# A change to a kernel

A Trainium2 kernel in raw Bass. Each change is traced through the code before it is run; then its result is given, and at the end why.

## The inputs

The reference program's inputs, by name, type and shape:

~~~text
L0_attn_x: float32 [1, 2048, 256]
L0_attn_Wqkv: float32 [256, 768]
L0_attn_Wlr: float32 [256, 12]
L0_attn_Wm: float32 [256, 4]
L0_attn_bm: float32 [4]
L0_attn_Ws: float32 [256, 4]
L0_attn_bs: float32 [4]
L0_attn_Wo: float32 [256, 256]
L0_attn_w0: float32 [4, 64, 64]
L0_attn_w1: float32 [4, 64, 64]
L0_attn_w2: float32 [4, 64, 64]
L0_attn_o_norm_g: float32 [64]
L0_attn_qk_scale: float32 [256, 2]
L0_attn_qk_offset: float32 [256, 2]
L0_ffn_gate_w: float32 [32, 256]
L0_ffn_gate_bias: float32 [32]
L0_ffn_fc1_w: float32 [128, 256]
L0_ffn_fc2_w: float32 [256, 128]
L0_ffn_w1: float32 [32, 128, 128]
L0_ffn_w2: float32 [32, 128, 128]
L0_ffn_shared_up_w: float32 [512, 256]
L0_ffn_shared_down_w: float32 [256, 512]
~~~

## The kernel

This version passes the check below. Parts that the changes do not touch are left out, as marked.

~~~python
import math
from contextlib import ExitStack
import concourse.bass as bass
from concourse import mybir
ALU = mybir.AluOpType
ACT = mybir.ActivationFunctionType
F32 = mybir.dt.float32
I32 = mybir.dt.int32
U32 = mybir.dt.uint32
AX_X = mybir.AxisListType.X
P = 128
D = 256
KT = D // P
HD = 64
NH = 4
G = 2
AHD = 128
NAH = D // AHD
E = 32
NG = 4
EPG = E // NG
SH = 512
SC = SH // P
EU = 4
ROW = P + EPG
# ... lines 26 to 34 stand in the diff
ATT_SCALE = AHD ** -0.5
ROUTED_SCALE = 2.5
NEG = -1e30
TAKEN = -2e30
NS = [(4.0848, -6.8946, 2.927), (3.9505, -6.3029, 2.6377), (3.7418, -5.5913, 2.3037),
      (2.8769, -3.1427, 1.2046), (2.8366, -3.0525, 1.2012)]
NI = len(NS)
LR, MOM, SCL, GATE, SMALL = 0, 12, 16, 20, 52
class Expect:
    def __init__(self, eng, sem, name, first=1, step=1):
        self.eng, self.sem, self.step, self.due = eng, sem, step, first
    def wait(self, skip=0):
        self.eng.wait_ge(self.sem, self.due)
        self.due += self.step + skip
def tiles_of(n):
    return [0] if n == 0 else [t for t in (2 * n - 1, 2 * n) if t < 16]
def build(nc, x, wall_d, rows_d, wo, fast_d, affine_d, fc1T, fc2T, e1T, e2T, upT, downT, ident_d, fixed_d, out):
    T = x.shape[0]
    NT = T // P
    LAST = NT - 1
    NL = NT // 2 + 1
    NJ = 2 * NT + NG - 1
    UNITS = NJ * HALVES
    SORT_STEP, SCAT_STEP = 1, 2
    xs_d = nc.dram_tensor("sorted_rows", [NJ * P, ROW], F32)
    cw_d = nc.dram_tensor("tile_weights", [NJ, P * EPG], F32)
    y_d = nc.dram_tensor("sorted_out", [NJ * P, P], F32)
    with ExitStack() as ctx:
        def sb(name, shape, dtype=F32):
            return ctx.enter_context(nc.sbuf_tensor(name, shape, dtype))
        def bank(name):
            return ctx.enter_context(nc.psum_tensor(name, [P, 512], F32))
        def sem(name):
            return ctx.enter_context(nc.semaphore(name))
        wall = sb("wall", [P, KT, 3 * D + SMALL])
        wo_s = sb("wo_s", [P, KT, D])
        gf_s = sb("gf_s", [P, KT, P + E])
        fc2_s = sb("fc2_s", [P, D])
        up_s = sb("up_s", [P, KT, SH])
        down_s = sb("down_s", [P, SC, D])
        e1_s = [sb(f"e1_s{b}", [P, EPG, P]) for b in range(RING)]
        e2_s = [sb(f"e2_s{b}", [P, EPG, P]) for b in range(RING)]
        xs = [sb(f"xs{b}", [P, ROW]) for b in range(RING)]
# ... lines 78 to 167 left out
        before = sb("before", [P, P])
# ... lines 169 to 242 left out
        SLOTS = sorted([(s, "shared", q) for q, s in enumerate(SHARED)] + [(FIRST + n, "rows", n) for n in range(UNITS)])
        at_slot = {s: (u, kind, n) for u, (s, kind, n) in enumerate(SLOTS)}
        def h_unit(i, k):
            return at_slot.get(PER * i + k, (None, None, None))
        def y_unit(i, k):
            return at_slot.get(PER * i + k - 2, (None, None, None))
        def turn_tile(i, k):
            n = PER * i + k - FIRST - 2
            j = 0 if n == -2 else (n + 3) // 2 if n >= -1 and n % 2 else NJ
            return j if j < NJ else None
        def shared_before(s):
            return sum(q + 2 <= s for q in SHARED)
# ... lines 255 to 265 left out
        def _(sp):
# ... lines 267 to 282 left out
            def load(j):
                b = j % RING
                if j >= RING:
                    sp.wait_ge(e_y, at_slot[FIRST + HALVES * (j - RING + 1) - 1][0] + 1)
# ... lines 287 to 325 left out
        def _(pool):
# ... lines 327 to 345 left out
                t, j = n // 2, n % 2
                if n == 0:
                    for b in range(2):
                        pool.wait_ge(e_ysto[b], 16 * ((NJ + 1 - b) // 2))
                pool.indirect_dma_start(
                    xsrc[:, t, j, 0:P], None, y_d[:, :],
                    bass.IndirectOffsetOnAxis(ap=dest_i[:, t, j:j + 1], axis=0)).then_inc(e_gat[t // 4], 16)
            def prep_n8(m):
                pool.wait_ge(e_ss8, m + 1)
                power(r8[:, 1, :], r8[:, 0, :], half, 8).then_inc(e_n8, 1)
            def prep_kl(m):
                pool.wait_ge(e_lr, m + 1)
                for g in range(G):
                    pool.wait_ge(e_dw[g], m)
                kk = qkn[:, D:2 * D].rearrange("p (h c) -> p h c", c=HD)
                vv = sl[:, 2 * D:3 * D].rearrange("p (h c) -> p h c", c=HD)
                for dst, src, n in ((kl0, kk, 0), (kl2, kk, 2), (vl1, vv, 1)):
                    ins = pool.tensor_tensor(dst[:, :, :], src, lr[:, :, n:n + 1].to_broadcast([P, NH, HD]), ALU.mult)
                ins.then_inc(e_kl, 1)
            def window(m):
                pool.wait_ge(e_as, m)
                pool.wait_ge(e_av, m)
                pool.wait_ge(e_rawv, m + 1)
                pool.tensor_copy(akT[:, :, 0, :], akT[:, :, 1, :])
                pool.tensor_copy(vw[:, 0, :], vw[:, 1, :]).then_inc(e_win, 1)
                pool.wait_ge(e_win, 2 * m + 1)
                pool.tensor_copy(vw[:, 1, :], raw[:, 2 * D:3 * D]).then_inc(e_win, 1)
            def restore_mask():
                pool.wait_ge(e_sm, 1)
                pool.wait_ge(e_later, 16 * NLATER)
                pool.tensor_copy(mask[:, 0, :], mask_prev[:, :]).then_inc(e_mask, 1)
            def k_u(i, g):
                pool.wait_ge(e_kc[g], i + 1)
                pool.tensor_tensor(kt[g][:, 3, :], ks[g][:, 1, :], ks[g][:, 2, :], ALU.mult).then_inc(e_ku[g], 1)
            def ss_pow(i, g):
                pool.wait_ge(e_sst[g], 3 * i + 1)
                power(r3[g][:, 2, :], r3[g][:, 1, :], half, 3).then_inc(e_pw[g], 1)
            def row_pow(m, g):
                pool.wait_ge(e_rn[g], m + 1)
                power(r3[g][:, 4, :], r3[g][:, 3, :], half, 3).then_inc(e_pw[g], 1)
            def rms_pow(i):
                pool.wait_ge(e_msq, 2 * i + 2)
                power(r4[:, 1, :], r4[:, 0, :], neghalf, 4).then_inc(e_rms, 1)
# ... lines 389 to 407 stand in the diff
                    for n, st in ((5, 1), (6, 4), (7, 6), (8, 8)):
                        fill[st] = fill.get(st, []) + [lambda n=n: prep_rstd(n)]
                for st in range(4 * NI):
                    for f in fill.get(st, []):
# ... lines 412 to 425 stand in the diff
                row_pow(0, g)
            prep_n8(0)
            for n in range(1, 5):
                prep_rstd(n)
            window(0)
            prep_kl(0)
            body(0, False)
            for i in range(1, LAST):
                body(i, False)
            body(LAST, True)
        @block.scalar
        def _(act):
            for g in range(G):
                act.dma_start(Wn[g][:, :, :], fast_d[g]).then_inc(e_ttw, 16)
            for dst, src in ((gf_s[:, :, 0:P], fc1T.rearrange("(k p) n -> p k n", p=P)),
                             (gf_s[:, :, P:P + E], wall_d[:, :, 3 * D + GATE:3 * D + SMALL]),
                             (up_s[:, :, :], upT.rearrange("(k p) n -> p k n", p=P))):
                act.dma_start(dst, src).then_inc(e_ffn_w, 16)
            for dst, src in ((down_s[:, :, :], downT.rearrange("(k p) n -> p k n", p=P)), (fc2_s[:, :], fc2T)):
                act.dma_start(dst, src).then_inc(e_ffn_w, 16)
            def a(out_, in_, func, **kw):
                return nc.scalar.activation(out_, in_, func, **kw)
            def ln_apply(n):
                act.wait_ge(e_shift, n)
                if n >= 2:
                    act.wait_ge(e_pt, n - 1)
                for t in tiles_of(n):
                    ins = a(xn[t % 4][:, :], x_all[:, t, :], ACT.Identity, bias=shift[:, t:t + 1], scale=rstd[:, t:t + 1])
                ins.then_inc(e_xn, 1)
            def ln_xnT(n):
                act.wait_ge(e_pt, n + 1)
                t = tiles_of(n)
                src = (M0 if n == 0 else HB)[:, 0:len(t) * D]
                a(xnT_all[:, t[0]:t[-1] + 1, :, :].rearrange("p n k c -> p (n k c)"), src, ACT.Copy).then_inc(e_xnT, 1)
            def gate_out(n):
                act.wait_ge(e_pre, n + 1)
                v = YB[:, 0:2 * (P + E)].rearrange("p (n c) -> p n c", n=2)
                for j in range(2):
                    a(xsrc[:, 2 * n:2 * n + 2, j, 0:P], v[:, :, 0:P], ACT.Copy)
                a(lg[:, 2 * n:2 * n + 2, :], v[:, :, P:P + E], ACT.Copy).then_inc(e_gl, 1)
            def gate_scores():
                act.wait_ge(e_gl, NT // 2)
                a(sc[:, :, :], lg[:, :, :], ACT.Sigmoid).then_inc(e_scores, 1)
            def prep_qk(m):
                act.wait_ge(e_pqa, m + 1)
                act.wait_ge(e_at, m)
                act.wait_ge(e_slv, m)
                a(sig[:, 0:2 * D], M0[:, :], ACT.Sigmoid)
                a(raw[:, 0:2 * D], M0[:, :], ACT.Copy).then_inc(e_rawqk, 1)
            def prep_v(m):
                act.wait_ge(e_pqb, m + 1)
                act.wait_ge(e_win, 2 * m)
                a(sig[:, 2 * D:3 * D], M1[:, 0:D], ACT.Sigmoid)
                a(raw[:, 2 * D:3 * D], M1[:, 0:D], ACT.Copy).then_inc(e_rawv, 1)
            def prep_small(m):
                act.wait_ge(e_z, m + 1)
                act.wait_ge(e_ttt, m)
                a(sgs[:, :], z[:, MOM:GATE], ACT.Sigmoid).then_inc(e_sgs, 1)
# ... lines 484 to 532 left out
            def h_sq(i, k):
                u, kind, n = h_unit(i, k)
                if u is None:
                    return
                flat = hb[u % RING][:, :, :].rearrange("p s t -> p (s t)")
                act.wait_ge(e_hs, 2 * u + 1)
                a(flat, flat, ACT.Square).then_inc(e_hs, 1)
            def y_side(i, k):
# ... lines 541 to 543 left out
                if kind == "rows" and n % HALVES == HALVES - 1:
                    done = n // HALVES
                    act.wait_ge(e_y, u + 1)
                    if done >= 2:
                        act.wait_ge(e_ysto[done % 2], 16 * (done // 2))
                    a(yo[done % 2][:, :], YB[:, 0:P], ACT.Copy).then_inc(e_yo, 1)
                if j is not None:
                    if j >= 2:
                        act.wait_ge(e_h, at_slot[FIRST + HALVES * (j - 1) - 1][0] + 1)
                    a(xsT[j % 2][:, :], YB[:, P:2 * P], ACT.Copy).then_inc(e_xsT, 1)
            def extra(i, k, half):
                n = ln_turn(i, k, half)
                if n is not None:
                    ln_xnT(n)
                    if n < NL - 1:
                        ln_apply(n + 1)
                n = gate_pair(i, k, half)
                if n is not None:
                    gate_out(n)
            def y_slot(i, k):
                y_side(i, k)
                extra(i, k, 0)
            def h_first(i, k):
                h_relu(i, k)
                extra(i, k, 1)
            def h_slot(i, k):
                h_first(i, k)
                h_sq(i, k)
            def probs(i):
                act.wait_ge(e_nb, i + 1)
                for h in range(NAH):
                    ins = a(pr[:, h].rearrange("p w k -> p (w k)"), sm[:, h].rearrange("p w k -> p (w k)"), ACT.Exp,
                            bias=r2[:, 1, h:h + 1], scale=ATT_SCALE, accum_out=r2[:, 2, h:h + 1])
                ins.then_inc(e_pr, 1)
            def probs_T(i):
                act.wait_ge(e_ap, i + 1)
                a(prT[:, :, :, :].rearrange("p h w k -> p (h w k)"), M1[:, :], ACT.Copy).then_inc(e_prT, 1)
            def comb_T(i):
                act.wait_ge(e_ct, i + 1)
                a(combT[:, :, :].rearrange("p h k -> p (h k)"), M1[:, 0:D], ACT.Copy).then_inc(e_combT, 1)
            def last_yT(n):
                act.wait_ge(e_yt, n + 1)
                a(yT[:, :, :].rearrange("p n c -> p (n c)"), HB[:, 0:2 * P], ACT.Copy).then_inc(e_yT, 1)
# ... lines 587 to 594 stand in the diff
                    last_yT(7)
                    comb_T(i)
                    return
                m = i + 1
                k_side(i, 0)
                k_side(i, 1)
                gate_sig(i)
                if i:
                    h_sq(i - 1, PER - 1)
                y_slot(i, 0)
                h_slot(i, 0)
                def to_exp():
                    act.preload_act_table_set("natural_log_exp_and_others")
                def to_sigmoid():
# ... lines 609 to 616 stand in the diff
                        15: [lambda: lr_ln(m), lambda: probs_T(i)], 16: [lambda: h_sq(i, 5)], 17: [to_sigmoid]}
                if i == SORT_STEP:
                    fill[0].append(gate_scores)
                if i == LAST - 1:
                    for n, st in ((0, 4), (1, 8), (2, 12), (3, 16)):
                        fill[st] = fill.get(st, []) + [lambda n=n: last_yT(n)]
                for st in range(4 * NI):
                    if st % 4 == 0:
                        for g in range(G):
                            xt(i, g, st // 4)
                    if st % 4 == 3:
                        for g in range(G):
                            ns_x(i, g, st // 4)
                    for f in fill.get(st, []):
                        f()
                y_slot(i, 6)
                comb_T(i)
                h_slot(i, 6)
# ... lines 635 to 641 stand in the diff
            act.preload_act_table_set("sigmoid_and_others")
            act.wait_ge(e_init, 2)
            ln_xnT(0)
            prep_qk(0)
            prep_v(0)
            prep_small(0)
            prep_sq8(0)
            for g in range(G):
                w_T(0, g)
            prep_vT(0)
            act.preload_act_table_set("natural_log_exp_and_others")
            lr_exp(0)
            prep_qkT(0)
            lr_ln(0)
            act.preload_act_table_set("sigmoid_and_others")
            ln_apply(1)
            body(0, False)
            for i in range(1, LAST):
                body(i, False)
            body(LAST, True)
        @block.tensor
        def _(pe):
            x_turn = [Expect(pe, e_x[g], f"x_turn{g}") for g in range(G)]
            xt_in = [Expect(pe, e_xt[g], f"xt_in{g}") for g in range(G)]
            am_in = [Expect(pe, e_am[g], f"am_in{g}") for g in range(G)]
            mp_in = [Expect(pe, e_mp[g], f"mp_in{g}") for g in range(G)]
            d_in = [Expect(pe, e_dgr[g], f"d_in{g}") for g in range(G)]
            wn_in = [Expect(pe, e_wn[g], f"wn_in{g}", first=2) for g in range(G)]
            kl_in = Expect(pe, e_kl, "kl_in")
            pe.wait_ge(e_ident, 16)
            pe.wait_ge(e_init, 2)
            def mm(out_, lhsT, rhs, start=True, stop=True):
                return pe.matmul(out_, lhsT, rhs, start=start, stop=stop)
            def ln_turned(n):
                pe.wait_ge(e_xn, n + 1)
                if n:
                    pe.wait_ge(e_xnT, n)
                for l, t in enumerate(tiles_of(n)):
                    for k in range(KT):
                        ins = pe.transpose((M0 if n == 0 else HB)[:, (l * KT + k) * P:(l * KT + k + 1) * P],
                                           xn[t % 4][:, k * P:(k + 1) * P], ident[:, :])
                ins.then_inc(e_pt, 1)
            def gate_rows(n):
# ... lines 685 to 692 left out
            def prefixes():
# ... lines 694 to 698 left out
            def prep_qk(m):
                pe.wait_ge(e_xnT, turned(m))
                pe.wait_ge(e_gh, m)
                mm(M0[:, :], xnT_all[:, m, 0, :], wall[:, 0, 0:2 * D], True, False)
# ... lines 703 to 706 left out
            def prep_v(m):
                pe.wait_ge(e_to, m)
                for k in range(KT):
                    ins = mm(M1[:, 0:D + GATE], xnT_all[:, m, k, :], wall[:, k, 2 * D:3 * D + GATE], k == 0, k == KT - 1)
                ins.then_inc(e_pqb, 1)
            def prep_mom(m):
                pe.wait_ge(e_sgs, m + 1)
                mm(M1[:, 0:NH], ones[:, :], sgs[:, 0:NH]).then_inc(e_mm, 1)
# ... lines 715 to 770 left out
            def turn_w(m, g):
                if isinstance(m, int):
                    if m == 0:
                        pe.wait_ge(e_ttw, 16 * G)
                    else:
                        pe.wait_ge(e_wn[g], m)
                else:
                    wn_in[g].wait()
                for w in range(3):
                    ins = pe.transpose(CA[g][0:HD, w * P:(w + 1) * P], Wn[g][:, w, :], ident[:, :])
                ins.then_inc(e_wt[g], 1)
# ... lines 782 to 812 left out
            def att_turn_p(i, last):
                pe.wait_ge(e_pr, i + 1)
                if last:
                    pe.wait_ge(e_to, i + 1)
                else:
                    pe.wait_ge(e_qkT, i + 2)
                for h in range(NAH):
                    for w in range(2):
                        n = 2 * h + w
                        ins = pe.transpose(M1[:, n * P:(n + 1) * P], pr[:, h, w, :], ident[:, :])
                ins.then_inc(e_ap, 1)
# ... lines 824 to 829 left out
            def turn_comb(i):
                pe.wait_ge(e_comb, i + 1)
                pe.wait_ge(e_prT, i + 1)
                for k in range(KT):
                    ins = pe.transpose(M1[:, k * P:(k + 1) * P], comb[:, k * P:(k + 1) * P], ident[:, :])
                ins.then_inc(e_ct, 1)
# ... lines 836 to 846 left out
            def shared_down(u, q):
                s = SHARED[q] + 2
                pe.wait_ge(e_hs, 2 * u + 2)
                pe.wait_ge(e_sd, q)
                if turns_before(s):
                    pe.wait_ge(e_xsT, turns_before(s))
                    pe.wait_ge(e_yo, max(0, min(NJ, (s - FIRST - 2) // HALVES)))
# ... lines 854 to 859 left out
            def h_slot(i, k):
                u, kind, n = h_unit(i, k)
                if u is not None:
                    if u == 0:
                        pe.wait_ge(e_xnT, NL)
                    else:
                        pe.wait_ge(e_hs, 2 * u - 1)
                    if kind == "shared":
                        ins = shared_up(n)
                    else:
                        j, b = n // HALVES, n // HALVES % RING
                        if n % HALVES == 0:
                            pe.wait_ge(e_xsT, j + 1)
                            pe.wait_ge(e_tile[b], 32 * (j // RING + 1))
                        for e in range(EU):
                            ins = mm(HB[:, e * P:(e + 1) * P], e1_s[b][:, n % HALVES * EU + e, :], xsT[j % 2][:, :])
                    ins.then_inc(e_h, 1)
                extra(i, k, 1)
            def y_slot(i, k):
                u, kind, n = y_unit(i, k)
                if kind == "shared":
                    shared_down(u, n).then_inc(e_y, 1)
                elif kind == "rows":
                    j, b = n // HALVES, n // HALVES % RING
                    pe.wait_ge(e_hw, n + 1)
                    if n % HALVES == 0:
                        pe.wait_ge(e_yo, j)
                        pe.wait_ge(e_xsT, min(j + 2, NJ))
                        pe.wait_ge(e_sd, shared_before(PER * i + k))
                    for e in range(EU):
                        first, final = n % HALVES == 0 and e == 0, n % HALVES == HALVES - 1 and e == EU - 1
                        ins = mm(YB[:, 0:P], hb[u % RING][:, e, :], e2_s[b][:, n % HALVES * EU + e, :], first, final)
                    ins.then_inc(e_y, 1)
                j = turn_tile(i, k)
                if j is not None:
                    turn_rows(j, PER * i + k)
                extra(i, k, 0)
            def extra(i, k, half):
                n = ln_turn(i, k, half)
                if n is not None:
                    ln_turned(n)
                n = gate_pair(i, k, half)
                if n is not None:
                    gate_rows(n)
            def last_turn(n):
                pe.wait_ge(e_hs, 2 * len(SLOTS))
                pe.wait_ge(e_ys, n + 1)
                pe.wait_ge(e_yT, n)
                for l in range(2):
                    ins = pe.transpose(HB[:, l * P:(l + 1) * P], ys[:, l, :], ident[:, :])
                ins.then_inc(e_yt, 1)
            def last_fc2(n):
                pe.wait_ge(e_yT, n + 1)
                pe.wait_ge(e_fin, n)
                pe.wait_ge(e_sd, len(SHARED))
                for l in range(2):
                    ins = mm(YB[:, l * D:(l + 1) * D], yT[:, l, :], fc2_s[:, :])
                ins.then_inc(e_f2, 1)
            def out_wo(i):
                pe.wait_ge(e_combT, i + 1)
                pe.wait_ge(e_comb, i + 1)
                for k in range(KT):
                    ins = mm(M0[:, 0:D], combT[:, k, :], wo_s[:, k, :], k == 0, k == KT - 1)
                ins.then_inc(e_out, 1)
            def body(i, last):
# ... lines 925 to 939 stand in the diff
                k_side(i, 0)
                k_side(i, 1)
                q_side(i)
                att_turn(i)
                y_slot(i, 0)
                grads(i, 0)
                grads(i, 1)
                h_slot(i, 0)
                prep_qk(m)
                sums(i, 0)
                sums(i, 1)
# ... lines 951 to 963 stand in the diff
                    for n, st in ((0, 6), (1, 10), (2, 14), (3, 18)):
                        fill[st] = fill.get(st, []) + [lambda n=n: last_fc2(n)]
                for st in range(4 * NI):
                    for g in range(G):
                        if st % 4 == 0:
                            ns_turn(g, st // 4 == NI - 1)
                            if st == 0 and g == 0:
                                h_slot(i, 1)
                        elif st % 4 == 1:
                            ns_gram(g, st // 4)
                            if st == 1 and g == 0:
                                y_slot(i, 2)
                        elif st % 4 == 2:
                            ns_square(g)
                        else:
                            ns_apply(g, st // 4)
                    for f in fill.get(st, []):
                        f()
                y_slot(i, 6)
                turn_comb(i)
                h_slot(i, 6)
                if i == LAST - 1:
                    last_turn(4)
# ... lines 987 to 997 stand in the diff
                turn_w(0, g)
            pe.wait_ge(e_const, 16 * NCONST)
            prep_qk(0)
            prep_qk_more(0)
            prep_v(0)
            prep_mom(0)
            prep_turn_v(0)
            prep_turn_qk(0)
            pe.wait_ge(e_ffn_w, 16 * NFFN)
            pe.wait_ge(e_later, 16 * NLATER)
            body(0, False)
            for i in range(1, LAST):
                body(i, False)
            body(LAST, True)
        @block.vector
        def _(dve):
            nc.vector.memset(half[:, :], 0.5)
            nc.vector.memset(neghalf[:, :], -0.5).then_inc(e_init, 1)
            nc.vector.memset(ones[:, :], 1.0)
            nc.vector.memset(beat[:, :, :, :], 0.0)
            nc.vector.memset(zero, 0.0)
            nc.vector.memset(akT[:, :, 1, :], 0.0)
            nc.vector.memset(vw[:, 1, :], 0.0)
            for g in range(G):
                nc.vector.memset(Mom[g][:, :, :], 0.0)
                nc.vector.memset(W1BD[g][:, :], 0.0)
                nc.vector.memset(WT[g][:, :, :], 0.0)
            nc.vector.memset(lt[:, :, :], 0.0).then_inc(e_init, 1)
            rt = Expect(dve, e_rt, "route_step")
            def heads(t, n):
                return t.rearrange("p (h c) -> p h c", h=n)
            def ln_stats(n):
                tiles = tiles_of(n)
                for t in tiles:
                    if t == 0:
                        dve.wait_ge(e_x0, 16)
                    elif t < 5:
                        dve.wait_ge(e_x1, 16)
                    else:
                        dve.wait_ge(e_x2, 16)
                    nc.vector.bn_stats(st6[:, t, :], x_all[:, t, :]).then_inc(e_stats, 1)
                for t in tiles:
                    dve.wait_ge(e_stats, tiles[0] + t + 1)
# ... lines 1041 to 1054 left out
            def prep_z(m):
                dve.wait_ge(e_rawv, m + 1)
                nc.vector.tensor_tensor(z[:, :], M1[:, D:D + GATE], bias[:, 0:GATE], ALU.add).then_inc(e_z, 1)
# ... lines 1058 to 1060 left out
            def prep_silu_v(m):
                dve.wait_ge(e_kl, m)
                dve.wait_ge(e_pnv, m)
                nc.vector.tensor_tensor(sl[:, 2 * D:3 * D], raw[:, 2 * D:3 * D], sig[:, 2 * D:3 * D], ALU.mult)\
                    .then_inc(e_slv, 1)
            def prep_ss8(m):
                dve.wait_ge(e_sq8, m + 1)
                nc.vector.tensor_reduce(r8[:, 0, :], heads(sq8[:, :], 8), AX_X, ALU.add).then_inc(e_ss8, 1)
# ... lines 1069 to 1078 left out
            def prep_mean(m):
                dve.wait_ge(e_mm, m + 1)
                for h in range(2):
                    c = slice(h * HD, (h + 1) * HD)
                    ins = nc.vector.tensor_scalar(mmc[c, :], M1[c, h:NH:2], 1.0 / P, None, ALU.mult)
                ins.then_inc(e_mmc, 1)
# ... lines 1085 to 1209 left out
            def q_norm(i):
                nc.vector.tensor_tensor(r4[:, 2, :], z[:, SCL:GATE], sgs[:, SCL - MOM:GATE - MOM], ALU.mult).then_inc(e_tf, 1)
                dve.wait_ge(e_tf, 3 * i + 1)
                dve.wait_ge(e_rms, i + 1)
                nc.vector.tensor_tensor(r4[:, 3, :], r4[:, 2, :], r4[:, 1, :], ALU.mult).then_inc(e_tf, 1)
                dve.wait_ge(e_tf, 3 * i + 2)
                nc.vector.tensor_tensor(heads(tt1[:, :], NH), heads(to[:, :], NH),
                                        r4[:, 3, :].unsqueeze(2).to_broadcast([P, NH, HD]), ALU.mult).then_inc(e_tf, 1)
                dve.wait_ge(e_tf, 3 * i + 3)
                nc.vector.tensor_tensor(heads(ttt[:, :], NH), heads(tt1[:, :], NH),
                                        og_s[:, :].unsqueeze(1).to_broadcast([P, NH, HD]), ALU.mult).then_inc(e_ttt, 1)
# ... lines 1221 to 1242 left out
            def att_out(i):
                nc.vector.wait_ge(e_pr, i + 1)
                nc.vector.reciprocal(r2[:, 3, :], r2[:, 2, :]).then_inc(e_at2, 1)
                dve.wait_ge(e_at2, 2 * i + 1)
                dve.wait_ge(e_av, i + 1)
                nc.vector.tensor_tensor(heads(att[:, :], NAH), heads(M0[:, 0:D], NAH),
                                        r2[:, 3, :].unsqueeze(2).to_broadcast([P, NAH, P]), ALU.mult).then_inc(e_at2, 1)
                dve.wait_ge(e_at2, 2 * i + 2)
                dve.wait_ge(e_ttt, i + 1)
                nc.vector.tensor_tensor(comb[:, :], att[:, :], ttt[:, :], ALU.add).then_inc(e_comb, 1)
# ... lines 1253 to 1378 left out
                        group_end(0), group_end(1), group_end(2), group_end(3), owners, owner_sum, owner_row, group_base,
                        rank, placed, own, high, low, indices,
                        chosen_sum, inverse, weights, picked(0), summed(0), picked(1), summed(1)]
                return [lambda: biased().then_inc(e_rt, 1)] + [after(step) for step in rest]
            def h_weight(i, k):
                u, kind, n = h_unit(i, k)
                if kind != "rows":
                    return
                j, b = n // HALVES, n // HALVES % RING
                dve.wait_ge(e_hs, 2 * u + 2)
                if n % HALVES == 0:
                    dve.wait_ge(e_gate[b], 32 * (j // RING + 1))
                c = n % HALVES * EU
                gate = cwb[b][:, :].rearrange("p (t e) -> p e t", e=EPG)[:, c:c + EU, :]
                nc.vector.tensor_tensor(hb[u % RING][:, :, :], hb[u % RING][:, :, :], gate, ALU.mult).then_inc(e_hw, 1)
            def shared_add(i, k):
                u, kind, q = y_unit(i, k)
                if kind != "shared":
                    return
                dve.wait_ge(e_y, u + 1)
                dve.wait_ge(e_ot, min(i + (k == PER - 1), q + 1))
                nc.vector.tensor_tensor(x_all[:, q, :], YB[:, D:2 * D], x_all[:, q, :], ALU.add).then_inc(e_sd, 1)
            def last_sum(n):
                if n % 2 == 0:
                    dve.wait_ge(e_gat[n // 2], 16 * 8)
                dve.wait_ge(e_yt, n)
                nc.vector.tensor_tensor(ys[:, :, :], xsrc[:, 2 * n:2 * n + 2, 0, 0:P], xsrc[:, 2 * n:2 * n + 2, 1, 0:P], ALU.add)\
                    .then_inc(e_ys, 1)
            def last_out(n):
                dve.wait_ge(e_f2, n + 1)
                dve.wait_ge(e_ot, min(2 * n + 2, NT))
                dve.wait_ge(e_sd, len(SHARED))
                if n >= 2:
                    dve.wait_ge(e_stored[n % 2], 16 * (n // 2))
                nc.vector.tensor_tensor(fin[n % 2][:, :, :], YB[:, :].rearrange("p (n c) -> p n c", n=2), x_all[:, 2 * n:2 * n + 2, :],
                                        ALU.add).then_inc(e_fin, 1)
            def total(i):
                dve.wait_ge(e_out, i + 1)
                dve.wait_ge(e_sd, shared_before(PER * i + PER - 2))
                nc.vector.tensor_tensor(x_all[:, i, :], M0[:, 0:D], x_all[:, i, :], ALU.add).then_inc(e_ot, 1)
            def body(i, last):
                if last:
                    q_gate(i)
# ... lines 1422 to 1432 stand in the diff
                    return
                m = i + 1
                k_side(i)
                if i:
# ... lines 1437 to 1456 stand in the diff
                    for n, st in ((0, 8), (1, 12), (2, 16), (3, 18)):
                        fill[st] = fill.get(st, []) + [lambda n=n: last_out(n)]
                if i == 0:
                    for n, st in ((5, 0), (6, 2), (7, 4), (8, 6)):
                        fill[st] = fill.get(st, []) + [lambda n=n: ln_stats(n)]
                    for n, st in ((5, 2), (6, 4), (7, 6), (8, 8)):
                        fill[st] = [lambda n=n: ln_shift(n)] + fill.get(st, [])
                for st in range(4 * NI):
                    for g in range(G):
                        if st % 4 in (1, 2):
# ... lines 1467 to 1489 stand in the diff
            ns_consts()
            dve.wait_ge(e_ttw, 16 * G)
            for g in range(G):
                row_sums(0, g)
            for g in range(G):
                dve.wait_ge(e_pw[g], 1)
                nc.vector.tensor_copy(nrm[g][:, :], r3[g][:, 4, :]).then_inc(e_up[g], 3)
            w_bd(0)
            dve.wait_ge(e_const, 16 * NCONST)
            prep_z(0)
            prep_silu_qk(0)
            prep_silu_v(0)
            prep_ss8(0)
            lr_a(0)
            prep_mean(0)
            ln_stats(1)
            ln_stats(2)
            prep_qkn(0)
            lr_b(0)
            ln_shift(1)
            ln_shift(2)
            ln_stats(3)
            ln_stats(4)
            lr_c(0)
            ln_shift(3)
            ln_shift(4)
            routing = route()
            dve.wait_ge(e_later, 16 * NLATER)
            nc.vector.tensor_scalar(before[:, :], fixed[:, 2, :], 0.0, None, ALU.is_lt)
            dve.wait_ge(e_jrow, 1)
            nc.vector.tensor_copy(jrow_f[:, :], jrow[:, :])
            nc.vector.tensor_scalar(jrow_p[:, :], jrow[:, 0:NT], float(P), None, ALU.mult).then_inc(e_jrow, 1)
            body(0, False)
            for i in range(1, LAST):
                body(i, False)
            body(LAST, True)
def kernel(**inputs):
    import numpy as np
    import concourse.bacc as bacc
    from concourse.bass_utils import run_bass_kernel_spmd as run
    a = {k.replace("L0_", ""): np.asarray(v) for k, v in inputs.items()}
    q, k = np.arange(P)[:, None], np.arange(P)[None, :]
    block = np.kron(np.eye(2), np.ones((HD, HD)))
# ... lines 1533 to 1553 left out
~~~

## The check

Each version is built for the chip and then run in the instruction-level simulator with its race detector on. The run must end, and the outputs must be finite and agree with the reference within bounds. A version can fail by a data race, a semaphore race, a deadlock, NaN or inf, wrong values, a read of memory that it has not written, or a refusal by the build. The simulator fills memory that was never written with NaN and refuses most reads of bytes that still belong to an earlier tile.

## Change 1, to the kernel above

~~~diff
--- before.py
+++ after.py
@@ -26,9 +26,10 @@
 RING = 3
 HALVES = EPG // EU
 PER = 8
-FIRST = 4 * PER + 3
-SHARED = [PER + 6, PER + 7, 2 * PER, 2 * PER + 1, 2 * PER + 3, 2 * PER + 4, 2 * PER + 5, 2 * PER + 7,
-          3 * PER, 3 * PER + 2, 3 * PER + 3, 3 * PER + 5, 3 * PER + 6, 4 * PER, 13 * PER + 1, 13 * PER + 3]
+FIRST = 4 * PER + 5
+SHARED = [2 * PER + 1, 2 * PER + 2, 2 * PER + 3, 2 * PER + 5, 2 * PER + 6, 2 * PER + 7,
+          3 * PER, 3 * PER + 1, 3 * PER + 3, 3 * PER + 4, 3 * PER + 6, 3 * PER + 7, 4 * PER, 4 * PER + 1,
+          13 * PER + 3, 13 * PER + 5]
 W0, W2, W1 = range(3)
 BASE_LR = 0.01
 LR_INV = BASE_LR + math.log(-math.expm1(-BASE_LR))
@@ -389,19 +390,17 @@
             def body(i, last):
                 if last:
                     rms_pow(i)
-                    while moved:
-                        moved.pop(0)()
                     return
                 m = i + 1
                 first = i == 0
                 k_u(i, 0)
                 k_u(i, 1)
-                move(i, "key side", 3)
+                move(i, "key side", 4)
                 for g in range(G):
                     ss_pow(i, g)
-                move(i, "momentum norm", 4)
-                fill = {3: [lambda: rms_pow(i), lambda: move(i, "output norm", 5)],
-                        9: [lambda: prep_n8(m), lambda: move(i, "key norm", 5)],
+                move(i, "momentum norm", 5)
+                fill = {3: [lambda: rms_pow(i), lambda: move(i, "output norm", 6)],
+                        9: [lambda: prep_n8(m), lambda: move(i, "key norm", 6)],
                         16: [lambda: window(m)], 17: [lambda: prep_kl(m)]}
                 if first:
                     fill[13] = [restore_mask]
@@ -412,14 +411,14 @@
                         f()
                 for g in range(G):
                     row_pow(m, g)
-                move(i, "row norm", 3)
+                move(i, "row norm", 2 * NT if i == LAST - 1 else 3)
             def move(i, behind, count):
                 order = ("key side", "momentum norm", "output norm", "key norm", "row norm")
                 at = (i, order.index(behind))
                 for n in range(count):
                     if at >= SCATTER_AT and len(moved) > 2 * NT or at >= GATHER_AT and moved:
                         moved.pop(0)()
-            SCATTER_AT, GATHER_AT = (2, 3), (13, 2)
+            SCATTER_AT, GATHER_AT = (2, 4), (13, 4)
             moved = [lambda n=n: scatter(n) for n in range(2 * NT)] + [lambda n=n: gather(n) for n in range(2 * NT)]
             prep_rstd(0)
             for g in range(G):
@@ -587,8 +586,9 @@
             def body(i, last):
                 if last:
                     gate_sig(i)
+                    last_yT(5)
+                    act.preload_act_table_set("natural_log_exp_and_others")
                     q_out(i)
-                    act.preload_act_table_set("natural_log_exp_and_others")
                     last_yT(6)
                     probs(i)
                     probs_T(i)
@@ -609,8 +609,8 @@
                     act.preload_act_table_set("sigmoid_and_others")
                 y_slot(i, 1)
                 fill = {0: [lambda: h_slot(i, 1)], 1: [lambda: y_slot(i, 2)], 2: [lambda: q_out(i)], 3: [lambda: h_slot(i, 2)],
-                        4: [lambda: prep_qk(m)], 5: [lambda: prep_v(m), lambda: y_slot(i, 3)], 6: [lambda: h_first(i, 3)],
-                        7: [lambda: prep_small(m), lambda: h_sq(i, 3)],
+                        4: [lambda: prep_qk(m)], 5: [lambda: prep_v(m), lambda: h_slot(i, 3)],
+                        7: [lambda: prep_small(m), lambda: y_slot(i, 3)],
                         8: [lambda: prep_sq8(m)], 9: [lambda: prep_vT(m), lambda: y_slot(i, 4), to_exp],
                         10: [lambda: h_first(i, 4)], 11: [lambda: lr_exp(m), lambda: h_sq(i, 4)], 12: [lambda: prep_qkT(m)],
                         13: [lambda: probs(i), lambda: y_slot(i, 5)], 14: [lambda: h_first(i, 5)],
@@ -635,7 +635,6 @@
                 y_slot(i, 7)
                 if i == LAST - 1:
                     last_yT(4)
-                    last_yT(5)
                 for g in range(G):
                     w_T(m, g)
                 h_first(i, 7)
@@ -925,15 +924,17 @@
                 if last:
                     q_side(i)
                     att_turn(i)
+                    last_turn(5)
                     q_out(i)
+                    last_fc2(5)
                     att_scores(i, True)
                     last_turn(6)
+                    att_turn_p(i, True)
                     last_fc2(6)
-                    att_turn_p(i, True)
                     att_pv(i)
                     last_turn(7)
+                    turn_comb(i)
                     last_fc2(7)
-                    turn_comb(i)
                     out_wo(i)
                     return
                 m = i + 1
@@ -951,13 +952,13 @@
                 prep_qk_more(m)
                 y_slot(i, 1)
                 fill = {2: [lambda: q_out(i)], 3: [lambda: h_slot(i, 2)], 4: [lambda: prep_v(m)],
-                        5: [lambda: y_slot(i, 3)], 6: [lambda: h_slot(i, 3)], 8: [lambda: prep_mom(m)],
+                        5: [lambda: h_slot(i, 3)], 7: [lambda: y_slot(i, 3)], 8: [lambda: prep_mom(m)],
                         9: [lambda: prep_turn_v(m), lambda: y_slot(i, 4)], 10: [lambda: h_slot(i, 4)],
                         11: [lambda: att_scores(i, False)], 12: [lambda: prep_turn_qk(m)],
                         13: [lambda: y_slot(i, 5)], 14: [lambda: h_slot(i, 5)],
                         15: [lambda: att_turn_p(i, False)], 16: [lambda: att_pv(i)]}
                 if i == SORT_STEP:
-                    fill[11] = [prefixes] + fill[11]
+                    fill[14] = [prefixes] + fill[14]
                 if i == LAST - 1:
                     for n, st in ((0, 3), (1, 7), (2, 11), (3, 15)):
                         fill[st] = fill.get(st, []) + [lambda n=n: last_turn(n)]
@@ -987,11 +988,8 @@
                     last_fc2(4)
                 out_wo(i)
                 y_slot(i, 7)
+                turn_w(m, 0)
                 h_slot(i, 7)
-                if i == LAST - 1:
-                    last_turn(5)
-                    last_fc2(5)
-                turn_w(m, 0)
                 turn_w(m, 1)
             ln_turned(0)
             for g in range(G):
@@ -1422,11 +1420,12 @@
                     att_scale(i)
                     last_sum(6)
                     q_ms(i)
+                    last_out(5)
                     att_mask(i)
                     att_max(i)
+                    q_norm(i)
                     last_sum(7)
                     last_out(6)
-                    q_norm(i)
                     att_out(i)
                     total(i)
                     last_out(7)
@@ -1437,20 +1436,20 @@
                     h_weight(i - 1, PER - 1)
                 q_gate(i)
                 grad(i)
+                shared_add(i, 0)
                 sum_copy(i, 0)
                 sum_copy(i, 1)
                 h_weight(i, 0)
                 x_first(i)
-                shared_add(i, 0)
                 fill = {0: [lambda: shared_add(i, 1), lambda: att_scale(i)], 2: [lambda: h_weight(i, 1), lambda: shared_add(i, 2)],
                         3: [lambda: q_ms(i)], 5: [lambda: q_norm(i), lambda: prep_silu_qk(m)],
-                        6: [lambda: h_weight(i, 2), lambda: prep_z(m), lambda: shared_add(i, 3)],
-                        7: [lambda: prep_silu_v(m)], 8: [lambda: prep_ss8(m)],
-                        9: [lambda: h_weight(i, 3), lambda: prep_mean(m)],
+                        6: [lambda: h_weight(i, 2), lambda: prep_z(m)],
+                        7: [lambda: prep_silu_v(m), lambda: h_weight(i, 3)], 8: [lambda: prep_ss8(m), lambda: shared_add(i, 3)],
+                        9: [lambda: prep_mean(m)],
                         10: [lambda: lr_a(m), lambda: prep_qkn(m), lambda: shared_add(i, 4)],
                         12: [lambda: att_mask(i)], 13: [lambda: att_max(i)],
                         14: [lambda: lr_b(m), lambda: shared_add(i, 5)], 15: [lambda: h_weight(i, 4)], 16: [lambda: lr_c(m)],
-                        17: [lambda: att_out(i)], 18: [lambda: h_weight(i, 5)]}
+                        18: [lambda: att_out(i)]}
                 if i == LAST - 1:
                     for n, st in ((0, 0), (1, 5), (2, 9), (3, 13)):
                         fill[st] = fill.get(st, []) + [lambda n=n: last_sum(n)]
@@ -1467,23 +1466,24 @@
                             (ns_a, ns_m)[st % 4 - 1](i, g, st // 4)
                         if st == 4 * NI - 1:
                             update(i, g)
-                        if routing and (i, st) >= (SORT_STEP, 1) and (g or i > SORT_STEP):
-                            routing.pop(0)()
                     for f in fill.get(st, []):
                         f()
+                    if st % 4 != 1 and (i, st) > (SORT_STEP, 1):
+                        for n in range(1 if i == SORT_STEP else 3 if st % 4 == 3 else 2):
+                            if routing:
+                                routing.pop(0)()
                 if i == LAST - 1:
                     last_sum(4)
                 shared_add(i, 6)
+                h_weight(i, 5)
                 renorm(m)
                 w_bd(m)
-                if i == LAST - 1:
-                    last_sum(5)
-                    last_out(4)
                 total(i)
                 shared_add(i, 7)
                 h_weight(i, 6)
                 if i == LAST - 1:
-                    last_out(5)
+                    last_out(4)
+                    last_sum(5)
             dve.wait_ge(e_init, 2)
             ln_stats(0)
             ln_first()
~~~

### Trace

1. Hunks in diff order.
 - Constants: FIRST 35 to 37; SHARED is now 17,18,19,21,22,23,24,25,27,28,30,31,32,33,107,109 (units through HB, YB, `hb`).
 - Pool body: the final drain goes; `move` counts become 4,5,6,6,3, with 32 for the row norm of i=14. SCATTER_AT is (2,4), GATHER_AT (13,4).
 - ACT last body: `last_yT(5)` enters (HB, `yT`) and the preload moves ahead of `q_out`.
 - ACT fill: `h_slot(i,3)` at step 5, before `y_slot(i,3)` at 7; `last_yT(5)` leaves i=14.
 - PE last body: `last_turn(5)`, `last_fc2(5)` enter; later pairs are reordered around `att_turn_p` and `turn_comb`.
 - PE fill: the same slot-3 swap; `prefixes` from step 11 to 14.
 - PE tail: `turn_w(m,0)` before `h_slot(i,7)`.
 - DVE last body: `last_out(5)`, `q_norm` move.
 - DVE fill: `shared_add` 0 and 3, `h_weight` 3 and 5, `att_out` move.
 - DVE routing: pops follow the fills and skip st%4==1. DVE tail: `last_out(4)`, `last_sum(5)` move.

2. Slot arithmetic. NT=16, NJ=35, HALVES=2, UNITS=70. Row units fill slots 37..106 and no SHARED entry falls there. SHARED has 16 entries for 16 tiles. The last unit is at 109 and its y at 111, which is (13,7); i=14 starts at 112. `last_turn` waits `e_hs` at 2*86, reached by `h_sq(13,5)`. No unit is left unserved.

3. Does the slot-3 swap put an h before the transpose it needs? `turn_tile` gives tile 0 at slot 37, (4,5), and tile j≥1 at 2j+36, always even. Slot 8i+3 is odd and is never 37, so `y_slot(i,3)` turns no tile. Tile 0 is turned at PE step 13 and `h_slot(4,5)` waits `e_xsT, 1` at step 14. Under the old FIRST, slot 35 was (4,3) and the swap would have hung; `FIRST = 4 * PER + 5` closes that.

4. Does the swap break the ring of three `hb` buffers? Unit u at slot 8i+3 reuses the buffer of u-3, in the dense region slot 8i, whose y is at 8i+2, PE step 1. Its h is at step 5. Middle case 67 (8,3): u-3 is slot 64, y at 66, done. `y_slot(i,3)` at step 7 needs `h_weight(i,1)`, DVE step 2. `h_weight(i,3)` at DVE step 7 needs the Square from ACT step 5, and `y_slot(i,5)` consumes it at PE step 13. No cycle.

5. The swap also reorders `extra(i,3,0)` and `extra(i,3,1)`. If `ln_turn` assigned consecutive n to both halves of slot 3 at i=0, `pe.wait_ge(e_xnT, n)` would never be met. `ln_turn` is left out. The densest layout is ruled out on other grounds: n=5 in `y_slot(0,2)` would make ACT wait for `ln_shift(6)` at DVE step 4, behind `q_ms` at step 3, which presumably needs `q_out` at ACT step 2. One turn per h slot through HB and one gate per y slot through YB fits `gate_scores` after `y_slot(1,1)`. This stays a residual risk, not a finding.

6. `h_weight(i,5)` now follows the loop. Its consumer is `y_slot(i,7)`, issued after `out_wo`; `out_wo` needs `e_comb` from `att_out` at DVE step 18, before `h_weight(i,5)` in DVE order. Between them DVE waits only on `y_slot(i,6)` and, in i=14, `e_yt` 4. `e_hw` still rises in unit order.

7. Shared adds. `shared_add(i,0)` waits for `y_slot(i,0)`, which PE issues before `grads`, so placing it ahead of `sum_copy` is reachable. `shared_add(i,3)` at step 8 precedes PE's next `shared_down` at step 9, which waits `e_sd, q`. For 109, `shared_down` at s=111 asks `e_yo` for min(35, 36)=35; tile 34's y is at 108, (13,4), so 35 arrives. Row 15's add at (13,7) asks `e_ot` for min(14,16)=14, and `total(13)` was just issued.

8. Gathers. Counts are 3 at (13, row norm), then 7, 12, 18, 24, then the remaining 8 at i=14's row norm: 32. `last_sum(0)` at step 0 needs 8 and 12 are issued by the momentum norm; `last_sum(2)` needs 16 of 18; `last_sum(4)` needs 24 and exactly 24 are out; `last_sum(6)` in i=15 needs 32. The removed drain is empty work, because `2 * NT if i == LAST - 1` empties the list. Scatters give 3, 27, 31, 32, finishing at i=4's momentum norm, well before tile 0's turn.

9. Last rounds. Can `last_yT(n)` overwrite `yT` under `last_fc2(n-1)`? PE issues fc2(4) in i=14, then turn 5, fc2 5, turn 6, fc2 6, turn 7, fc2 7. The Trainium skill's TensorE page states that matmuls start and complete in program order, so `e_yt` at n+1 implies fc2(n-1) is done.
 Waits: turn 5 needs `e_ys` 6 from the end of i=14 and `e_yT` 5. fc2(5) needs `e_fin` 5 from `last_out(4)`, also i=14. `last_sum(6)` needs `e_yt` 6. fc2(6) needs `e_fin` 6, and DVE runs `last_out(5)` before `att_mask`. Turn 7 needs `last_sum(7)`, ahead of `att_out`. `turn_comb` needs `e_comb` and `e_prT`. fc2(7) needs `e_fin` 7, from `last_out(6)` before `att_out`; ACT runs `last_yT(7)` before `comb_T`, and `out_wo` follows. Every wait has an earlier producer.

10. `turn_w(m,0)` earlier: `e_wn[0]` presumably comes from `renorm(m)`, which does not depend on `h_slot(i,7)`. ACT's `w_T(m,1)` waits for PE past `h_slot(i,7)`, which needs the relu of slot 6, already issued by ACT in `h_slot(i,6)`. No loop.

11. Routing against `prefixes`. New pops at i=1 fall at steps 2,3,4,6,7,8,10,11,12,14,...: nine before PE reaches step 14, the tenth at step 14, the eleventh at step 15. At step 16 `lr_c` waits on ACT, which sits behind PE's step-15 apply, so `prefixes` may need at most eleven. Before, ten pops had come by step 10 and a twelfth could still come. A consumer at position ten is safe in both versions; only a prerequisite of exactly twelve would hang. The leading list is left out.
 By the end of i=2 there are places for 14+35=49 pops, against about 39 when the old scatter began, so the later scatter has more slack.

12. The bank written by `prefixes` is left out. Gates seem finished by step 14 of i=1, and the first shared h and y now come later (17 and 19), so HB and YB look idle. An M bank there would be a new hazard, but nothing printed shows one.

13. Weighing: the printed waits close every moved access. The riskiest access is `last_turn(5)`/`last_yT(5)` on HB and `yT` in the last body, closed by `pe.wait_ge(e_yT, n)` and PE order. Remaining doubt lies in the unseen `ln_turn` and `prefixes`; a hang would be the likeliest failure. The forecast is a pass.

Verdict before the run: it passes the check (chance of passing: 70 in 100).

### Result

The version passed the check. It also gave the right result on a Trainium2 chip.

## Why change 1 passed

A near version deadlocked:

~~~text
DeadlockException: Deadlock detected!
simulate(): machine quiescent with 14 timeline(s) still parked — deadlock:
  Core 0: DVE waits for PL, PL waits for DVE.
  Core 0: DVE is stuck at I-13990 (EventSemaphore, just before kernel.py:1405): y_gathered3 (Sem242) is 48 and must be >= 128. PL I-1559 (DMACopy, kernel.py:351) would add 16, but comes 2 instructions after I-1556, where PL is stuck; 4 more instructions would add to it.
  Core 0: PL is stuck at I-1556 (TensorTensor, kernel.py:331): ms (Sem195) is 30 and must be >= 32. DVE I-13993 (TensorReduce, kernel.py:1207) would add 1, but comes 2 instructions after I-13990, where DVE is stuck; 1 more instruction would add to it.
[cut]
~~~

From that version to this one:

~~~diff
--- before.py
+++ after.py
@@ -391,6 +391,4 @@
                 if last:
                     rms_pow(i)
-                    while moved:
-                        moved.pop(0)()
                     return
                 m = i + 1
@@ -414,5 +412,5 @@
                 for g in range(G):
                     row_pow(m, g)
-                move(i, "row norm", 3)
+                move(i, "row norm", 2 * NT if i == LAST - 1 else 3)
             def move(i, behind, count):
                 order = ("key side", "momentum norm", "output norm", "key norm", "row norm")
~~~

The tightest place is the Pool queue entering the last tile. On DVE, `last_sum(6)` stands before `q_ms(i)` and runs `dve.wait_ge(e_gat[n // 2], 16 * 8)`, that is, 128 on `e_gat[3]`, which gathers 24 to 31 raise.

With `GATHER_AT` at (13,4), 3 gathers go out in tile 13. Tile 14 adds 4, 5, 6 and 6, making 24. The near version's row norm added 3, making 27, so group 3 had 3 × 16 = 48: the message's 48. The other 5 stood in the drain behind `rms_pow(i)`, which waits for `e_msq` at 32. That needs the `q_ms` that DVE issues after `last_sum(6)`. The message shows this: 30 against 32, five DMAs outstanding (one named, "4 more"), and DVE and Pool waiting on each other.

`2 * NT if i == LAST - 1` issues all eight remaining gathers before `rms_pow(15)`. Removing the drain is then inert.

The original kernel was protected by its counts: 13 gathers in tile 13 and up to 20 in tile 14 cover 32. The rule, from the code and the message: a queue executes in order, so what releases a wait may not stand behind an instruction that needs the waiter.

The trace in hindsight. The forecast was right. Step 8 decided it: the totals 3, 7, 12, 18, 24 and 32 recount, and it saw that `last_sum(6)` needs all 32. It did not spell out the cycle through `rms_pow`, and step 13 named another place as the riskiest.

Step 6 is false in "Between them DVE waits only on `y_slot(i,6)` and, in i=14, `e_yt` 4": in i=14 `last_out(3)` also waits for `e_f2` at 4, and `last_sum(4)` for `e_gat[2]` at 128. Both have earlier producers. `update(i, g)` at step 19 and the routing pops, in i=1 at steps 18 and 19 and in i=2 at step 18, also stand between them; their waits are in left-out lines.

Steps 5, 10, 11 and 12 rested on left-out lines (`ln_turn`, `renorm`, the routing list, `prefixes`). The pass settles that none of them fails in the simulator.

To carry over. When a change retimes work handed out in counted batches on one queue, total the batches at each consumer's wait, and check that no remainder sits behind an instruction that needs that consumer's engine to advance.
